# A change to a kernel

A Trainium2 kernel in Tile for eight cores. Each change is traced through the code before it is run; then its result is given, and at the end why.

## The inputs

From the reference program:

~~~python
kernel_name = 'mk_seq_postln_d2_jaxref_r8_389827'
~~~

The reference program's inputs, by name, type and shape, before any split over the cores:

~~~text
L0_attn_x: bfloat16 [8, 256, 128]
L0_attn_wave_w: bfloat16 [16, 128]
L0_attn_wave_b: bfloat16 [16]
L0_attn_kernel_w: bfloat16 [512, 128]
L0_attn_kernel_b: bfloat16 [512]
L0_attn_out_w: bfloat16 [128, 128]
L0_ffn_ln_g: bfloat16 [128]
L0_ffn_ln_b: bfloat16 [128]
L0_ffn_abel_w: bfloat16 [128, 128]
L0_ffn_abel_b: bfloat16 [128]
L0_ffn_gate_w_moe: bfloat16 [128, 8]
L0_ffn_gate_b_moe: bfloat16 [8]
L0_ffn_w1: bfloat16 [8, 128, 512]
L0_ffn_b1: bfloat16 [8, 512]
L0_ffn_w2: bfloat16 [8, 512, 128]
L0_ffn_b2: bfloat16 [8, 128]
L0_ffn_gens: bfloat16 [3, 128, 128]
L0_ffn_mix_w: bfloat16 [256, 1]
L0_ffn_mix_b: bfloat16 [1]
L1_attn_qkv_w: bfloat16 [384, 128]
L1_attn_qkv_b: bfloat16 [384]
L1_attn_proj_w: bfloat16 [128, 128]
L1_attn_proj_b: bfloat16 [128]
L1_ffn_Wg: bfloat16 [128, 8]
L1_ffn_W1: bfloat16 [8, 128, 256]
L1_ffn_W2: bfloat16 [8, 128, 256]
L1_ffn_W3: bfloat16 [8, 256, 128]
~~~

## The kernel

This version passes the check below. Parts that the changes do not touch are left out, as marked.

~~~python
import numpy as np
import ml_dtypes
import concourse.bass as bass
from concourse import mybir
F32 = mybir.dt.float32
F16 = mybir.dt.float16
BF = mybir.dt.bfloat16
I16 = mybir.dt.int16
U32 = mybir.dt.uint32
ALU = mybir.AluOpType
ACT = mybir.ActivationFunctionType
AX = mybir.AxisListType
EPS = 1e-5
SQ = 6
def input_shard_spec():
    return {"L0_attn_x": (("core_a", "core_b", "hbm"), None, None)}
def _tables():
    p = np.arange(128)
    rho = p % 8
    eye = np.eye(128, dtype=np.float32)
    cols = []
    cols.append(-np.stack([p, p + 128], 1).astype(np.float32))
    cols.append(rho[:, None].astype(np.float32))
    le = np.stack([(rho <= s) for s in range(7)], 1).astype(np.float32)
    eq = -np.stack([(rho == s) for s in range(8)], 1).astype(np.float32)
    cols += [le, eq]
    cols.append(np.tile(np.arange(8, dtype=np.float32), (128, 1)))
    cols.append(-np.stack([(p // 16 == h) for h in range(8)], 1).astype(np.float32))
    cols.append(np.full((128, 2), -0.5, np.float32))
    cols.append(np.full((128, 1), 32.0, np.float32))
    cols.append(-np.stack([(p % 32) // 8 == 1, (p % 32) // 8 == 2], 1).astype(np.float32))
    c32 = np.concatenate(cols, 1)
    J = np.zeros((96, 8, 8, 32), np.float32)
    Jc = np.zeros((96, 8, 32), np.float32)
    Jb = np.zeros((96, 8, 64), np.float32)
    sig = np.arange(8)[:, None]
    pp = np.arange(32)[None, :]
    for part in range(3):
        for h in range(8):
            J[part * 8 + h, :, h, :] = 8 * pp + sig
            J[24 + part * 8 + h, :, h, :] = 1.0
            Jc[part * 8 + h, h, :] = 8 * pp[0]
            Jc[48 + part * 8 + h, h, :] = 1.0
            Jb[part * 8 + h, h, :] = 8 * np.arange(64)
            Jb[72 + part * 8 + h, h, :] = 1.0
    l = np.arange(256)
    Q1 = (31 - (l[None, :] // 8) == np.arange(32)[:, None]).astype(np.float32)
    b = ml_dtypes.bfloat16
    J = J.reshape(96, 4, 2, 8, 32).transpose(0, 1, 3, 2, 4)
    JJ = np.concatenate([J.reshape(96, 2048), Jc.reshape(96, 256), Jb.reshape(96, 512)], 1)
    r = np.arange(32)[:, None]
    bb = np.arange(64)[None, :]
    M = np.where(((bb <= r) | (bb >= 33 + r)) & (bb >= 1), 0.0, np.where(bb < 32, -8192.0, 8192.0))
    Q1 = np.concatenate([Q1, np.tile(M[:, None, :], (1, 8, 1)).reshape(32, 512).astype(np.float32)], 1)
    early = np.concatenate([eye.astype(b), np.ascontiguousarray(c32.astype(np.float32)).view(b)], 1)
    return np.ascontiguousarray(early), JJ.astype(b), Q1.astype(b)
def kernel(tc, ins, outs):
    nc = tc.nc
# ... lines 59 to 62 left out
    q1d = nc.inline_tensor(q1n, name="tabq")
    with (
        tc.sbuf_pool(name="wt", bufs=1) as wp,
        tc.sbuf_pool(name="act", bufs=6) as ap_,
        tc.sbuf_pool(name="wk", bufs=3) as wk,
        tc.psum_pool(name="pa", bufs=4) as pA,
# ... lines 69 to 71 left out
    ):
        def A_(shape, dt, name):
            return pA.tile(shape, dt, name=name, tag="A")
        def B_(shape, dt, name):
            return pB.tile(shape, dt, name=name, tag="B")
        def R_(shape, dt, name):
            return pR.tile(shape, dt, name=name, tag="R")
        def C_(shape, dt, name):
            return pC.tile(shape, dt, name=name, tag="C")
        V, S, P, T = nc.vector, nc.scalar, nc.gpsimd, nc.tensor
        def W(shape, dt, name):
            return wp.tile(shape, dt, name=name)
        ones = W([128, 256], BF, "ones")
        V.memset(ones[:], 1.0)
        tl = W([1, 2], F32, "tl")
        S.activation(tl[:, 0:1], ones[0:1, 0:1], ACT.Gelu)
        early = W([128, en.shape[1]], BF, "early")
        nc.scalar.dma_start(out=early, in_=ed[:, :])
# ... lines 90 to 93 left out
        nc.scalar.dma_start(out=wvb[0:1, :], in_=ins["L0_attn_wave_b"][:].rearrange("(a c) -> a c", a=1))
        xb = W([128, 2, 128], BF, "xb")
        nc.sync.dma_start(out=xb[:], in_=ins["L0_attn_x"][0].rearrange("(t p) c -> p t c", p=128))
        kwn = W([128, 4, 128], BF, "kwn")
        nc.sync.dma_start(out=kwn[:], in_=ins["L0_attn_kernel_w"].rearrange("(r p) c -> p r c", p=128))
# ... lines 99 to 102 left out
        nc.sync.dma_start(out=kbn[:], in_=bass.AP(tensor=kb.tensor, offset=0, ap=[[1, 32], [64, 8], [1, 33]]))
        jt = W([96, 2816], BF, "jt")
        nc.sync.dma_start(out=jt[:, 2048:2816], in_=jd[:, 2048:2816])
        nc.sync.dma_start(out=jt[:, 0:2048], in_=jd[:, 0:2048])
        gns = W([128, 3, 128], BF, "gns")
        nc.sync.dma_start(out=gns[:], in_=ins["L0_ffn_gens"].rearrange("g a b -> a g b"))
# ... lines 109 to 123 left out
        c32 = early[:, 128:].bitcast(F32)
        eye16 = W([128, 128], F16, "eye16")
        S.copy(out=eye16[:], in_=eye)
        e32t = W([128, 128], F32, "e32t")
        S.copy(out=e32t[:], in_=eye)
        eye32 = e32t[:]
        o = 0
# ... lines 131 to 138 left out
        lom = c32[:, o + 37:o + 39]
        dle = W([128, 7, 128], F16, "dle")
        deq = W([128, 8, 128], F16, "deq")
        P.tensor_mul(dle[:], eye.unsqueeze(1).to_broadcast([128, 7, 128]), mle.unsqueeze(2).to_broadcast([128, 7, 128]))
        P.tensor_mul(deq[:], eye.unsqueeze(1).to_broadcast([128, 8, 128]), meq.unsqueeze(2).to_broadcast([128, 8, 128]))
        gate = W([128, 8], BF, "gate")
        nc.sync.dma_start(out=gate[:], in_=ins["L0_ffn_gate_w_moe"][:, :])
# ... lines 146 to 180 left out
        P.tensor_copy(out=gate32[:], in_=gate[:])
        wg32 = W([128, 8], F32, "wg32")
        P.tensor_copy(out=wg32[:], in_=wg[:])
        lng32 = W([128, 2], F32, "lng32")
        P.tensor_copy(out=lng32[:], in_=lng[:])
        mixb32 = W([128, 1], F32, "mixb32")
        P.tensor_scalar(out=mixb32[:], in0=mixb[:], scalar1=0.5, scalar2=1.0, op0=ALU.mult, op1=ALU.mult)
# ... lines 188 to 194 left out
        V.tensor_copy(out=xT[:], in_=pt[:])
# ... lines 196 to 202 left out
        V.tensor_copy(out=wvT[:], in_=pt[:])
# ... lines 204 to 208 left out
        def rot_steps():
# ... lines 210 to 216 left out
            gnT = wk.tile([128, 3, 128], BF, name="gnT", tag="gnT")
# ... lines 218 to 221 left out
            for k in range(6, 1, -1):
                gk = wk.tile([128, 3, 128], F16, name="gk", tag="gk")
# ... lines 224 to 229 left out
                if k > 2:
                    w16 = wk.tile([128, 3, 128], F16, name="ew", tag="ew")
                    S.copy(out=w16[:], in_=pe[:])
                    if k == 4:
                        yield
            ex = wk.tile([128, 3, 128], F32, name="ex", tag="ex")
            V.tensor_add(ex[:], pe[:], ga[:])
            yield
            for s in range(SQ + 1):
                e16 = wk.tile([128, 3, 128], F16, name="e16", tag="ew")
                S.copy(out=e16[:], in_=ex[:])
                pf = R_([128, 3, 128], F16, "pf")
                for g in range(3):
                    T.transpose(pf[:, g], e16[:, g], eye16[:])
                eT = wk.tile([128, 3, 128], F16, name="eT", tag="gk")
                S.copy(out=eT[:], in_=pf[:])
                if s == SQ:
                    break
                pe = R_([128, 3, 128], F32, "pe")
                for g in range(3):
                    T.matmul(pe[:, g], lhsT=eT[:, g], rhs=e16[:, g], start=True, stop=True)
                ex2 = wk.tile([128, 3, 128], F32, name="ex", tag="ex")
                V.scalar_tensor_tensor(out=ex2[:], in0=ex[:], scalar=2.0, in1=pe[:], op0=ALU.mult, op1=ALU.add)
                ex = ex2
                yield
            yield
            pe = R_([128, 128], F32, "pe")
            T.matmul(pe[:], lhsT=eT[:, 0], rhs=e16[:, 1], start=True, stop=True)
            f32_ = wk.tile([128, 128], F32, name="f32_", tag="df")
            P.tensor_add(f32_[:], ex[:, 0], ex[:, 1])
            f2 = wk.tile([128, 128], F32, name="f2", tag="xnp")
            V.tensor_add(f2[:], f32_[:], pe[:])
            f16_ = wk.tile([128, 128], F16, name="f16_", tag="ew")
            S.copy(out=f16_[:], in_=f2[:])
            pf = R_([128, 128], F16, "pf")
            T.transpose(pf[:], f16_[:], eye16[:])
            fT = wk.tile([128, 128], F16, name="fT", tag="gk")
            S.copy(out=fT[:], in_=pf[:])
            yield
            pe = R_([128, 128], F32, "pe")
            T.matmul(pe[:], lhsT=fT[:], rhs=e16[:, 2], start=True, stop=True)
            f3 = wk.tile([128, 128], F32, name="f3", tag="df")
# ... lines 272 to 274 left out
            yield
            pf = R_([128, 128], F32, "pf")
            T.transpose(pf[:], rot[:, 0:128], eye32)
            rotT = W([128, 128], F32, "rotT")
            S.copy(out=rotT[:], in_=pf[:])
            pe = R_([128, 1], F32, "pe")
            T.matmul(pe[:], lhsT=rotT[:], rhs=mwn32[:], start=True, stop=True)
            S.copy(out=rot[:, 128:129], in_=pe[:])
        th0 = W([128, 2, 8], F32, "th0")
        th1 = W([128, 2, 8], F32, "th1")
        S.activation(th0[:], pw[:, :, 0::2], ACT.Tanh, scale=0.5)
        S.activation(th1[:], pw[:, :, 1::2], ACT.Tanh)
        kwT = W([128, 8, 64], BF, "kwT")
        pt = B_([128, 4, 128], BF, "pt")
        for r in range(4):
            T.transpose(pt[:, r], kwn[:, r], eye)
        S.copy(out=kwT[:].rearrange("c h b -> c (h b)"), in_=pt[:].rearrange("c a b -> c (a b)"))
        kwd = W([128, 8, 64], F16, "kwd")
        V.memset(kwd[:, :, 0:1], 0.0)
# ... lines 294 to 298 left out
        xoE = W([16, 128], F16, "xoE")
        ka = W([128, 2, 8, 33], F16, "ka")
        dk = W([128, 2, 8, 32], F16, "dk")
        ndk = W([128, 2, 8, 32], F16, "ndk")
        def prep_pk(t):
            pk = (A_ if t == 0 else B_)([128, 8, 33], F32, "pk")
            for qi in range(16):
                q = 16 * t + qi
                T.matmul(pk[:], lhsT=xm[:, q], rhs=kwT[:, :, 31 - q:64 - q], start=(qi == 0), stop=False)
            T.matmul(pk[:], lhsT=q1[:, 128 * t:128 * t + 128], rhs=kbn[:], start=False, stop=True)
            S.copy(out=ka[:, t], in_=pk[:])
            V.tensor_copy(out=kab[:, t], in_=pk[:, :, 0::32])
            V.tensor_sub(dk[:, t], ka[:, t, :, 1:33], ka[:, t, :, 0:32])
        fr = W([128, 2, 8], F32, "fr")
        V.tensor_scalar(out=fr[:], in0=th0[:], scalar1=7.5, scalar2=8.5, op0=ALU.mult, op1=ALU.add)
        vv = W([128, 2, 4, 8], F32, "vv")
        V.reciprocal(out=vv[:, :, 0, :], in_=fr[:])
        t15 = W([128, 2, 8], F32, "t15")
        V.tensor_scalar(out=t15[:], in0=th1[:], scalar1=-1.0, scalar2=15.5, op0=ALU.mult, op1=ALU.add)
        for t in range(2):
            V.scalar_tensor_tensor(out=vv[:, t, 1, :], in0=vv[:, t, 0, :], scalar=nlc[:, t:t + 1], in1=t15[:, t, :], op0=ALU.mult, op1=ALU.add)
        V.scalar_tensor_tensor(out=vv[:, :, 2, :], in0=vv[:, :, 0, :], scalar=rho, in1=vv[:, :, 1, :], op0=ALU.mult, op1=ALU.add)
        t16 = W([128, 2, 8], F32, "t16")
        V.tensor_scalar(out=t16[:], in0=t15[:], scalar1=0.5 - 2.0 ** -18, scalar2=None, op0=ALU.add)
        V.scalar_tensor_tensor(out=vv[:, :, 3, :], in0=vv[:, :, 0, :], scalar=-256.0, in1=t16[:], op0=ALU.mult, op1=ALU.add)
        ss = W([128, 2, 4, 3, 8], BF, "ss")
        r1 = W([128, 2, 4, 8], F32, "r1")
        V.tensor_copy(out=ss[:, :, :, 0, :], in_=vv[:])
        V.tensor_sub(r1[:], vv[:], ss[:, :, :, 0, :])
        V.tensor_copy(out=ss[:, :, :, 1, :], in_=r1[:])
        V.tensor_sub(ss[:, :, :, 2, :], r1[:], ss[:, :, :, 1, :])
        xo = W([128, 2, 8, 128], F16, "xo")
        rs_it = rot_steps()
        def rstep(n=1):
            for _ in range(n):
                next(rs_it, None)
        def prep_xo():
            for k in range(2):
                for hh in range(2):
                    px = A_([128, 512], F32, "px")
                    T.matmul(px[:], lhsT=xTr[:, 4 * k:4 * k + 4, :].rearrange("c s p -> c (s p)"), rhs=owx[:, 4 * hh:4 * hh + 4, :], start=True, stop=True)
                    S.copy(out=xo[:, k, 4 * hh:4 * hh + 4].rearrange("p a b -> p (a b)"), in_=px[:])
            nc.sync.dma_start(out=xoE[0:8, :], in_=xo[0:1, 0])
            nc.sync.dma_start(out=xoE[8:16, :], in_=xo[127:128, 1])
        prep_pk(0)
        sT = W([96, 256], BF, "sT")
        pt = B_([96, 256], BF, "pt")
        for t in range(2):
            T.transpose(pt[:, 128 * t:128 * t + 128], ss[:, t].rearrange("p a b c -> p (a b c)"), eye)
        S.copy(out=sT[:], in_=pt[:])
        fb = W([128, 2, 8, 64], F16, "fb")
        P.tensor_copy(out=fb[:], in_=fr[:].unsqueeze(3).to_broadcast([128, 2, 8, 64]))
        pt = B_([128, 128], BF, "pt")
        T.transpose(pt[:], own[:], eye)
        owT = W([128, 128], BF, "owT")
        S.copy(out=owT[:], in_=pt[:])
        owx = W([128, 8, 128], BF, "owx")
        xTr = W([128, 8, 32], BF, "xTr")
        S.copy(out=xTr[:], in_=xT[:].rearrange("c (p s) -> c s p", s=8))
        P.tensor_mul(owx[:], owT[:].unsqueeze(1).to_broadcast([128, 8, 128]), mhd.unsqueeze(2).to_broadcast([128, 8, 128]))
        rstep()
        kbf = W([32, 8, 64], F16, "kbf")
        P.memset(kbf[:, :, 0:1], 0.0)
        P.tensor_sub(kbf[:, :, 1:64], kbb[:, :, 0:63], kbb[:, :, 1:64])
        u2 = W([128, 2, 2, 8], F32, "u2")
        V.tensor_copy(out=u2[:, :, 0, :], in_=vv[:, :, 1, :])
        V.scalar_tensor_tensor(out=u2[:, :, 1, :], in0=vv[:, :, 0, :], scalar=255.0, in1=vv[:, :, 1, :], op0=ALU.mult, op1=ALU.add)
        n2 = W([128, 2, 2, 8], I16, "n2")
        S.activation(n2[:], u2[:], ACT.Relu)
        n2f = W([128, 2, 2, 8], F32, "n2f")
        V.tensor_scalar(out=n2f[:], in0=n2[:], scalar1=31.0, scalar2=None, op0=ALU.min)
        e2 = W([128, 2, 2, 8], F32, "e2")
        V.tensor_sub(e2[:], n2f[:], u2[:])
        cnt = W([128, 2, 2, 8], F32, "cnt")
        V.scalar_tensor_tensor(out=cnt[:, :, 0, :], in0=e2[:, :, 0, :], scalar=0.0, in1=n2f[:, :, 0, :], op0=ALU.is_lt, op1=ALU.add)
        V.scalar_tensor_tensor(out=cnt[:, :, 1, :], in0=e2[:, :, 1, :], scalar=0.0, in1=n2f[:, :, 1, :], op0=ALU.is_le, op1=ALU.add)
        V.tensor_scalar(out=cnt[:, :, 1, :], in0=cnt[:, :, 1, :], scalar1=-1.0, scalar2=32.0, op0=ALU.mult, op1=ALU.add)
        keep = W([128, 2, 2, 8], F32, "keep")
        V.tensor_scalar(out=keep[:, :, 0, :], in0=e2[:, :, 0, :], scalar1=0.0, scalar2=None, op0=ALU.is_ge)
        V.tensor_scalar(out=keep[:, :, 1, :], in0=e2[:, :, 1, :], scalar1=0.0, scalar2=None, op0=ALU.is_le)
        def prep_nd(t):
            pu = B_([128, 256], F32, "puc")
            T.matmul(pu[:], lhsT=sT[:, 128 * t:128 * t + 128], rhs=jt[:, 2048:2304], start=True, stop=True)
            ncx = wk.tile([128, 256], I16, name="ncx", tag="nt")
            S.activation(ncx[:], pu[:], ACT.Relu)
            ec = wk.tile([128, 256], F16, name="ec", tag="ee")
            V.scalar_tensor_tensor(out=ec[:], in0=ncx[:], scalar=31.0, in1=pu[:], op0=ALU.min, op1=ALU.subtract)
            V.scalar_tensor_tensor(out=ndk[:, t].rearrange("p a b -> p (a b)"), in0=ec[:], scalar=0.0,
                                   in1=dk[:, t].rearrange("p a b -> p (a b)"), op0=ALU.is_lt, op1=ALU.mult)
        def prep_edge(t):
            ts_ = slice(128 * t, 128 * t + 128)
            cn = A_([128, 512], F32, "cn")
            T.matmul(cn[:], lhsT=sT[:, ts_], rhs=jt[:, 2304:2816], start=True, stop=False)
            T.matmul(cn[:], lhsT=q1[:, ts_], rhs=q1[:, 256:768], start=False, stop=True)
            ci = wk.tile([128, 512], I16, name="ci", tag="nt")
            civ = ci[:].rearrange("p (h e b) -> p h e b", h=8, e=2)
            cnv = cn[:].rearrange("p (h e b) -> p h e b", h=8, e=2)
            S.activation(civ[:, :, 0, :], cnv[:, :, 0, :], ACT.Relu)
            S.activation(civ[:, :, 1, :], cnv[:, :, 1, :], ACT.Relu, scale=-1.0, bias=c32t)
            kd = A_([128, 8, 64], F32, "kd")
            T.matmul(kd[:], lhsT=q1[:, ts_], rhs=kbf[:], start=True, stop=False)
            T.matmul(kd[:], lhsT=xT[:, ts_], rhs=kwd[:], start=False, stop=True)
            pr = wk.tile([128, 512], F32, name="pr", tag="pr")
            V.scalar_tensor_tensor(out=pr[:], in0=ci[:], scalar=32.0, in1=kd[:].rearrange("p a b -> p (a b)"), op0=ALU.min, op1=ALU.mult)
            V.tensor_reduce(out=red[:, t], in_=pr[:].rearrange("p (h e b) -> p h e b", h=8, e=2), axis=AX.X, op=ALU.add)
            tm = wk.tile([128, 2, 8], F32, name="tm", tag="tm")
            V.tensor_mul(tm[:, 0], cnt[:, t, 0], kab[:, t, :, 0])
            V.tensor_mul(tm[:, 1], cnt[:, t, 1], kab[:, t, :, 1])
            V.scalar_tensor_tensor(out=edge[:, t, 0], in0=tm[:, 0], scalar=-1.0, in1=red[:, t, :, 0], op0=ALU.mult, op1=ALU.subtract)
            V.tensor_sub(edge[:, t, 1], red[:, t, :, 1], tm[:, 1])
            pt = B_([16, 128], F16, "pt")
            T.transpose(pt[:], edge[:, t].rearrange("p a b -> p (a b)"), eye16[:])
            V.tensor_copy(out=edT[:, ts_], in_=pt[:])
        def stage_edge(t, zp):
            T.matmul(zp, lhsT=edT[:, 128 * t:128 * t + 128], rhs=xoE[:], start=False, stop=True, skip_group_check=True)
        def ln_stats(xr, both):
            st = wk.tile([128, 6], F32, name="st", tag="st")
            mv = wk.tile([128, 2], F32, name="mv", tag="mv")
            V.bn_stats(out=st[:], in_=xr)
            V.bn_aggr(out=mv[:], in_=st[:])
            n = 2 if both else 1
            pv = wk.tile([128, 2], F32, name="pv", tag="pv")
            V.tensor_scalar(out=pv[:, 0:1], in0=mv[:, 1:2], scalar1=EPS, scalar2=None, op0=ALU.add)
            if both:
                V.tensor_scalar(out=pv[:, 1:2], in0=mv[:, 1:2], scalar1=1.0 + EPS, scalar2=EPS * EPS, op0=ALU.mult, op1=ALU.add)
            rs = wk.tile([128, 2], F32, name="rs", tag="rs")
            P.tensor_tensor(out=rs[:, 0:n], in0=pv[:, 0:n], in1=mhalf[:, 0:n], op=ALU.pow)
            return mv, rs
        x1 = W([128, 2, 128], F32, "x1")
        xn16 = W([128, 256], F16, "xn16")
        xn32 = W([128, 256], F32, "xn32")
        def stage_u(t, k):
            ts_ = slice(128 * t, 128 * t + 128)
            uu = []
            for bb in range(2):
                b = 2 * k + bb
                u_ = A_([128, 512], F32, "uu")
                T.matmul(u_[:], lhsT=sT[:, ts_], rhs=jt[:, 512 * b:512 * b + 512], start=True, stop=True)
                uu.append(u_)
            return uu
        def stage_mat(t, k, uu=None):
            ts_ = slice(128 * t, 128 * t + 128)
            am = wk.tile([128, 8, 4, 32], F16, name="am", tag="am")
            if uu is None:
                uu = stage_u(t, k)
            ww = [A_([128, 512], F32, "ww") for _ in range(2)]
            for s4 in range(4):
                s = 4 * k + s4
                wv = ww[s4 // 2][:].rearrange("p (h s q) -> p h s q", h=8, s=2)[:, :, s4 % 2, :]
                T.matmul(wv, lhsT=eye16[:], rhs=ka[:, t, :, 0:32], start=True, stop=False)
                T.matmul(wv, lhsT=(dle[:, s] if s < 7 else eye16[:]), rhs=dk[:, t], start=False, stop=False)
                T.matmul(wv, lhsT=deq[:, s], rhs=ndk[:, t], start=False, stop=True)
            nt = wk.tile([128, 1024], I16, name="nt", tag="nt")
            w16 = wk.tile([128, 1024], F16, name="w16", tag="w16")
            ee = wk.tile([128, 1024], F16, name="ee", tag="ee")
            for bb in range(2):
                sb = slice(512 * bb, 512 * bb + 512)
                S.activation(nt[:, sb], uu[bb][:], ACT.Relu)
                V.scalar_tensor_tensor(out=ee[:, sb], in0=nt[:, sb], scalar=31.0, in1=uu[bb][:], op0=ALU.min, op1=ALU.subtract)
            for bb in range(2):
                S.copy(out=w16[:, 512 * bb:512 * bb + 512], in_=ww[bb][:])
            ea = ee
            V.tensor_scalar(out=ea[:].bitcast(I16), in0=ee[:].bitcast(I16), scalar1=0x7fff, scalar2=None, op0=ALU.bitwise_and)
            dd = wk.tile([128, 2, 512], F16, name="dd", tag="dd")
            V.tensor_mul(dd[:], ea[:].rearrange("p (b x) -> p b x", b=2), fb[:, t].rearrange("p a b -> p (a b)").unsqueeze(1).to_broadcast([128, 2, 512]))
            gg = dd[:].rearrange("p b x -> p (b x)")
            V.tensor_scalar(out=gg, in0=dd[:].rearrange("p b x -> p (b x)"), scalar1=1.0, scalar2=1.0, op0=ALU.min, op1=ALU.subtract)
            V.tensor_mul(am[:].rearrange("p h (b s) q -> p b h (s q)", b=2), gg.rearrange("p (b h x) -> p b h x", b=2, h=8),
                         w16[:].rearrange("p (b h x) -> p b h x", b=2, h=8))
            return am
        def stage_z(t, k, am, zp):
            ec_ = am[:, :, 0, 0] if k == 0 else am[:, :, 3, 31]
            V.tensor_mul(ec_, ec_, keep[:, t, k])
            aps = B_([128, 8, 128], F16, "aps")
            for h in range(8):
                T.transpose(aps[:, h], am[:, h].rearrange("p s q -> p (s q)"), eye16[:])
            aT = wk.tile([128, 8, 128], F16, name="aT", tag="aT")
            S.copy(out=aT[:].rearrange("p a b -> p (a b)"), in_=aps[:].rearrange("p a b -> p (a b)"))
            for h in range(8):
                T.matmul(zp, lhsT=aT[:, h], rhs=xo[:, k, h], start=(k == 0 and h == 0), stop=False, skip_group_check=True)
        def stage_ln(t, zp):
            X_ = R_ if t == 0 else B_
            ts_ = slice(128 * t, 128 * t + 128)
            xr = wk.tile([128, 128], F32, name="xr", tag="xr")
            V.tensor_add(xr[:], zp, xb[:, t])
            mv, rs = ln_stats(xr[:], True)
            xnp = wk.tile([128, 128], F32, name="xnp", tag="xnp")
            V.tensor_scalar(out=xnp[:], in0=xr[:], scalar1=mv[:, 0:1], scalar2=rs[:, 1:2], op0=ALU.subtract, op1=ALU.mult)
            pt = X_([128, 128], F32, "pt")
            T.transpose(pt[:], xnp[:], eye32)
            V.tensor_scalar(out=xn32[:, ts_], in0=pt[:], scalar1=lng32[:, 0:1], scalar2=lng32[:, 1:2], op0=ALU.mult, op1=ALU.add)
            S.activation(xn16[:, ts_], pt[:], ACT.Identity, scale=lng32[:, 0:1], bias=lng32[:, 1:2])
            V.tensor_scalar(out=x1[:, t], in0=xr[:], scalar1=mv[:, 0:1], scalar2=rs[:, 0:1], op0=ALU.subtract, op1=ALU.mult)
        wds = [W([128, 8], F32, "wd%d" % t) for t in range(2)]
        def gating(t, xT32, g32, gb, X_=None):
            pl = (X_ or B_)([128, 8], F32, "pl")
            lg = wk.tile([128, 8], F32, name="lg", tag="lg")
            T.matmul(pl[:], lhsT=xT32[:, 128 * t:128 * t + 128], rhs=g32[:], start=True, stop=True)
            if gb is not None:
                V.tensor_add(lg[:], pl[:], gb[:])
            else:
                V.tensor_copy(out=lg[:], in_=pl[:])
            m8 = wk.tile([128, 8], F32, name="m8", tag="m8")
            i8 = wk.tile([128, 8], U32, name="i8", tag="i8")
            V.max_with_indices(m8[:], i8[:], lg[:])
            i8f = wk.tile([128, 2], F32, name="i8f", tag="i8f")
            d = wk.tile([128, 1], F32, name="d", tag="d")
            V.tensor_sub(d[:], m8[:, 0:1], m8[:, 1:2])
            th = wk.tile([128, 1], F32, name="th", tag="th")
            S.activation(th[:], d[:], ACT.Tanh, scale=0.5)
            V.tensor_copy(out=i8f[:], in_=i8[:, 0:2])
            w12 = wk.tile([128, 2], F32, name="w12", tag="w12")
            V.tensor_scalar(out=w12[:, 0:1], in0=th[:], scalar1=0.5, scalar2=0.5, op0=ALU.mult, op1=ALU.add)
            V.tensor_scalar(out=w12[:, 1:2], in0=th[:], scalar1=-0.5, scalar2=0.5, op0=ALU.mult, op1=ALU.add)
            oh = wk.tile([128, 2, 8], F32, name="oh", tag="oh")
            for j in range(2):
                V.tensor_scalar(out=oh[:, j], in0=io8, scalar1=i8f[:, j:j + 1], scalar2=w12[:, j:j + 1], op0=ALU.is_equal, op1=ALU.mult)
            V.tensor_add(wds[t][:], oh[:, 0], oh[:, 1])
        w1v = w1s[:].rearrange("c e (p k) -> c e k p", k=4)
        b1v = b1s.rearrange("c e (p k) -> c e k p", k=4)
        def up0(t, e2):
            ts_ = slice(128 * t, 128 * t + 128)
            hs = ap_.tile([128, 2, 4, 128], F16, name="hs", tag="hs")
            for ee_ in range(2):
                ph = A_([128, 512], F32, "ph")
                e = 2 * e2 + ee_
                for k in range(4):
                    pv_ = ph[:, 128 * k:128 * k + 128]
                    T.matmul(pv_, lhsT=w1v[:, e, k, :], rhs=xn16[:, ts_], start=True, stop=False)
                    T.matmul(pv_, lhsT=b1v[:, e, k, :], rhs=ones[:, 0:128], start=False, stop=True)
                S.activation(hs[:, ee_].rearrange("p k q -> p (k q)"), ph[:], ACT.Gelu)
            return hs
        def accum(t, e, ps, init, macc):
            if e == 0 and init is None:
                V.tensor_scalar(out=macc, in0=ps, scalar1=wds[t][:, 0:1], scalar2=None, op0=ALU.mult)
            else:
                V.scalar_tensor_tensor(out=macc, in0=ps, scalar=wds[t][:, e:e + 1], in1=(init if e == 0 else macc), op0=ALU.mult, op1=ALU.add)
        macc = W([128, 2, 128], F32, "macc")
        def down0(t, e2, hs):
            pp = A_([128, 2, 128], F32, "dn")
            for ee_ in range(2):
                e = 2 * e2 + ee_
                ps = pp[:, ee_]
                for k in range(4):
                    T.matmul(ps, lhsT=hs[:, ee_, k], rhs=w2s[:, e, k], start=(k == 0), stop=False, skip_group_check=True)
                T.matmul(ps, lhsT=ones[:, 0:128], rhs=b2s[:, e], start=False, stop=True, skip_group_check=True)
            for ee_ in range(2):
                accum(t, 2 * e2 + ee_, pp[:, ee_], None, macc[:, t])
        ab = W([128, 2, 128], F32, "ab")
        xa = W([128, 2, 128], F32, "xa")
        sab = W([128, 2], F32, "sab")
        def abel(t):
            pa = B_([128, 128], F32, "pab")
            T.matmul(pa[:], lhsT=xn16[:, 128 * t:128 * t + 128], rhs=abw[:], start=True, stop=False)
            T.matmul(pa[:], lhsT=ones[:, 0:128], rhs=abb, start=False, stop=True)
            S.activation(ab[:, t], pa[:], ACT.Gelu)
            jk = wk.tile([128, 128], F32, name="jk", tag="jk")
            V.scalar_tensor_tensor(out=jk[:], in0=ab[:, t], scalar=1.0, in1=mwa[:], op0=ALU.mult, op1=ALU.mult, accum_out=sab[:, t:t + 1])
            V.scalar_tensor_tensor(out=xa[:, t], in0=x1[:, t], scalar=2.0, in1=ab[:, t], op0=ALU.mult, op1=ALU.add)
        x2 = W([128, 2, 128], F32, "x2")
        x2T = W([128, 2, 256], F16, "x2T")
        def mix(t):
            ts_ = slice(128 * t, 128 * t + 128)
            pt = B_([128, 128], F32, "pt")
            T.transpose(pt[:], macc[:, t], eye32)
            mT = wk.tile([128, 128], F32, name="mT", tag="oT")
            S.copy(out=mT[:], in_=pt[:])
            pn = B_([128, 129], F32, "pn")
            T.matmul(pn[:], lhsT=mT[:], rhs=rot[:], start=True, stop=True)
            sm = wk.tile([128, 1], F32, name="sm", tag="sm")
            V.tensor_add(sm[:], pn[:, 128:129], sab[:, t:t + 1])
            th = wk.tile([128, 1], F32, name="th", tag="th")
# ... lines 571 to 573 left out
            df = wk.tile([128, 128], F32, name="df", tag="df")
            V.tensor_sub(df[:], pn[:, 0:128], ab[:, t])
            g = wk.tile([128, 1], F32, name="g", tag="d")
            V.tensor_scalar(out=g[:], in0=th[:], scalar1=0.5, scalar2=0.5, op0=ALU.mult, op1=ALU.add)
            xr = wk.tile([128, 128], F32, name="xr", tag="xr")
            V.scalar_tensor_tensor(out=xr[:], in0=df[:], scalar=g[:], in1=xa[:, t], op0=ALU.mult, op1=ALU.add)
            mv, rs = ln_stats(xr[:], False)
            V.tensor_scalar(out=x2[:, t], in0=xr[:], scalar1=mv[:, 0:1], scalar2=rs[:, 0:1], op0=ALU.subtract, op1=ALU.mult)
            pt = B_([128, 128], F32, "pt")
            T.transpose(pt[:], x2[:, t], eye32)
            S.copy(out=x2T[:, 0, ts_], in_=pt[:])
            V.tensor_sub(x2T[:, 1, ts_], pt[:], x2T[:, 0, ts_])
        acc = C_([128, 2, 128], F32, "acc")
        uu00 = stage_u(0, 0)
        prep_nd(0)
        m00 = stage_mat(0, 0, uu00)
        prep_pk(1)
        rstep()
        zp0 = acc[:, 0]
        prep_xo()
        prep_nd(1)
        rstep()
        m01 = stage_mat(0, 1)
        stage_z(0, 0, m00, zp0)
        rstep()
        m10 = stage_mat(1, 0)
        prep_edge(0)
        stage_z(0, 1, m01, zp0)
        stage_edge(0, zp0)
        rstep()
        zp1 = acc[:, 1]
        m11 = stage_mat(1, 1)
        prep_edge(1)
        stage_ln(0, zp0)
        stage_z(1, 0, m10, zp1)
        rstep()
        gating(0, xn32, gate32, gateb, R_)
        stage_z(1, 1, m11, zp1)
        stage_edge(1, zp1)
        rstep()
        for c4 in range(4):
            P.memset(bz[:, 1408 * c4:1408 * c4 + 1408], 0.0)
        nc.sync.dma_start(out=b1s[0:1], in_=ins["L0_ffn_b1"][:, :].rearrange("(a e) f -> a e f", a=1))
        nc.sync.dma_start(out=abb[0:1, :], in_=ins["L0_ffn_abel_b"][:].rearrange("(a c) -> a c", a=1))
        nc.sync.dma_start(out=b2s[0:1], in_=ins["L0_ffn_b2"][:, :].rearrange("(a e) f -> a e f", a=1))
        nc.sync.dma_start(out=qvb[0:1, :], in_=ins["L1_attn_qkv_b"][256:384].rearrange("(a c) -> a c", a=1))
        nc.sync.dma_start(out=prb[0:1, :], in_=ins["L1_attn_proj_b"][:].rearrange("(a c) -> a c", a=1))
        qs = W([128, 4, 256], F16, "qs")
        qm = W([128, 4, 256], F16, "qm")
        ks = W([128, 4, 256], F16, "ks")
        va = W([128, 2, 16, 17], F16, "va")
        P.memset(va[:], 1.0)
        mx = W([128, 2, 4, 4, 32], F16, "mx")
        P.memset(mx[:], 0.0)
        x3 = W([128, 2, 128], F32, "x3")
        x3T16 = W([128, 256], F16, "x3T16")
        x3T32 = W([128, 256], F32, "x3T32")
        def qkv(t):
            ts_ = slice(128 * t, 128 * t + 128)
            hi = wk.tile([128, 1024], F16, name="hi", tag="g2")
            for r in (1, 0):
                pq = A_([128, 512], F32, "pq")
                for g in range(4):
                    o_ = pq[:, 128 * g:128 * g + 128]
                    for hl in range(2):
                        T.matmul(o_, lhsT=qkT[:, r, g], rhs=x2T[:, hl, ts_], start=(hl == 0), stop=False)
                    T.matmul(o_, lhsT=qkb[:, r, g], rhs=ones[:, 0:128], start=False, stop=True)
                S.copy(out=hi[:, 512 * r:512 * r + 512], in_=pq[:])
                V.scalar_tensor_tensor(out=(qs if r == 0 else ks)[:, :, ts_], in0=hi[:, 512 * r:512 * r + 512].rearrange("p (g q) -> p g q", g=4), scalar=lom[:, r:r + 1],
                                       in1=pq[:].rearrange("p (g q) -> p g q", g=4), op0=ALU.mult, op1=ALU.add)
            pv_ = B_([128, 128], F32, "pv")
            for hl in range(2):
                T.matmul(pv_[:], lhsT=x2T[:, hl, ts_], rhs=vwT[:], start=(hl == 0), stop=False)
            T.matmul(pv_[:], lhsT=ones[:, 0:128], rhs=qvb, start=False, stop=True)
            S.copy(out=va[:, t, :, 0:8], in_=pv_[:].rearrange("p (h d) -> p h d", h=16))
            V.tensor_sub(va[:, t, :, 8:16], pv_[:].rearrange("p (h d) -> p h d", h=16), va[:, t, :, 0:8])
        mxp = W([128, 2, 2, 4, 4], F16, "mxp")
        def rowmax_part(t, kt):
            ts_ = slice(128 * t, 128 * t + 128)
            for i in range(4):
                sl = slice(32 * i, 32 * i + 32)
                psc = B_([128, 4, 128], F32, "psc")
                for g in range(4):
                    T.matmul(psc[:, g], lhsT=qs[sl, g, ts_], rhs=ks[sl, g, 128 * kt:128 * kt + 128], start=True, stop=True)
                V.tensor_reduce(out=mxp[:, t, kt, :, i:i + 1], in_=psc[:], axis=AX.X, op=ALU.max, negate=True)
        def rowmax(t):
            ts_ = slice(128 * t, 128 * t + 128)
            V.tensor_tensor(out=mx[:, t, :, :, 24:25].rearrange("p g i o -> p g (i o)"), in0=mxp[:, t, 0], in1=mxp[:, t, 1], op=ALU.min)
            pm = B_([128, 4, 128], F16, "pm")
            for g in range(4):
                T.transpose(pm[:, g], mx[:, t, g].rearrange("p a b -> p (a b)"), eye16[:])
            V.tensor_add(qm[:, :, ts_], pm[:], qs[:, :, ts_])
        def att(t):
            ts_ = slice(128 * t, 128 * t + 128)
            po = R_([128, 16, 17], F32, "po")
            for i in range(4):
                sl = slice(32 * i, 32 * i + 32)
                pe_ = wk.tile([128, 4, 2, 128], F16, name="pex", tag="g2")
                for g2 in range(2):
# ... lines 673 to 682 left out
            if t == 1:
                S.activation(tl[:, 0:1], pe_[0:1, 3, 1, 0:1], ACT.Silu)
            return po
        def proj(t, po):
            ts_ = slice(128 * t, 128 * t + 128)
            rc = wk.tile([128, 16, 1], F32, name="rc", tag="rc")
            V.reciprocal(out=rc[:], in_=po[:, :, 16:17])
            ol = wk.tile([128, 16, 8], F32, name="ol", tag="jk")
            V.tensor_copy(out=ol[:], in_=po[:, :, 8:16])
            V.tensor_add(ol[:], ol[:], po[:, :, 0:8])
            oo = wk.tile([128, 16, 8], F32, name="oo", tag="oo")
            V.tensor_mul(oo[:], ol[:], rc[:].to_broadcast([128, 16, 8]))
            pt = B_([128, 128], F32, "pt")
            T.transpose(pt[:], oo[:].rearrange("p h d -> p (h d)"), eye32)
            oT = wk.tile([128, 128], F32, name="oT", tag="oT")
            V.tensor_copy(out=oT[:], in_=pt[:])
            pp = B_([128, 128], F32, "pp")
            T.matmul(pp[:], lhsT=oT[:], rhs=prT[:], start=True, stop=False)
            T.matmul(pp[:], lhsT=ones[:, 0:128], rhs=prb, start=False, stop=True)
            xr = wk.tile([128, 128], F32, name="xr", tag="xr")
            V.tensor_add(xr[:], pp[:], x2[:, t])
            mv, rs = ln_stats(xr[:], False)
            V.tensor_scalar(out=x3[:, t], in0=xr[:], scalar1=mv[:, 0:1], scalar2=rs[:, 0:1], op0=ALU.subtract, op1=ALU.mult)
            pt = B_([128, 128], F32, "pt")
            T.transpose(pt[:], x3[:, t], eye32)
            V.tensor_copy(out=x3T32[:, ts_], in_=pt[:])
            S.copy(out=x3T16[:, ts_], in_=pt[:])
        m1v = m1s[:].rearrange("c e (p k) -> c e k p", k=2)
        m2v = m2s[:].rearrange("c e (p k) -> c e k p", k=2)
        def up1(t, e2):
            ts_ = slice(128 * t, 128 * t + 128)
            ph = A_([128, 512], F32, "ph1")
            pg = A_([128, 512], F32, "pg1")
# ... lines 716 to 721 left out
            sl_ = wk.tile([128, 512], F16, name="sl", tag="ee")
            S.activation(sl_[:], ph[:], ACT.Silu)
            sg = ap_.tile([128, 2, 2, 128], F16, name="sg", tag="hs")
            V.tensor_mul(sg[:].rearrange("p e k q -> p (e k q)"), pg[:], sl_[:])
            return sg
        def down1(t, e2, sg):
            pp = (C_ if e2 % 2 == 0 else R_)([128, 2, 128], F32, "dn")
            for ee_ in range(2):
                e = 2 * e2 + ee_
                ps = pp[:, ee_]
                for k in range(2):
                    T.matmul(ps, lhsT=sg[:, ee_, k], rhs=m3s[:, e, k], start=(k == 0), stop=(k == 1), skip_group_check=True)
            for ee_ in range(2):
                accum(t, 2 * e2 + ee_, pp[:, ee_], x3[:, t], macc[:, t])
        mine = W([128, 2, 128], BF, "mine")
        def fin(t):
            mv, rs = ln_stats(macc[:, t], False)
            V.tensor_scalar(out=mine[:, t], in0=macc[:, t], scalar1=mv[:, 0:1], scalar2=rs[:, 0:1], op0=ALU.subtract, op1=ALU.mult)
        h00 = up0(0, 0)
# ... lines 741 to 769 left out
        V.tensor_copy(out=vwT[:], in_=pt[:, 2])
        V.tensor_copy(out=prT[:], in_=pt[:, 3])
# ... lines 772 to 830 left out
~~~

## The check

Each version is built for the chip and then run in the instruction-level simulator with its race detector on. The run must end, and the outputs must be finite and agree with the reference within bounds. A version can fail by a data race, a semaphore race, a deadlock, NaN or inf, wrong values, a read of memory that it has not written, or a refusal by the build. The simulator fills memory that was never written with NaN and refuses most reads of bytes that still belong to an earlier tile. Tile gives a tile its slot at its first write; tiles of one tag take their slots in the order in which the code first writes them, while other ready work may be reordered; a deadlock over slots is found when the kernel is built.

## Change 1, to the kernel above

~~~diff
--- before.py
+++ after.py
@@ -11,6 +11,7 @@
 ACT = mybir.ActivationFunctionType
 AX = mybir.AxisListType
 EPS = 1e-5
+IF_ENG = (mybir.EngineType.PE, mybir.EngineType.Activation, mybir.EngineType.DVE)
 SQ = 6
 def input_shard_spec():
     return {"L0_attn_x": (("core_a", "core_b", "hbm"), None, None)}
@@ -360,6 +361,15 @@
         kbf = W([32, 8, 64], F16, "kbf")
         P.memset(kbf[:, :, 0:1], 0.0)
         P.tensor_sub(kbf[:, :, 1:64], kbb[:, :, 0:63], kbb[:, :, 1:64])
+        fl = W([128, 17], BF, "fl")
+        V.tensor_scalar(out=fl[:, 0:16], in0=fr[:].rearrange("p t h -> p (t h)"), scalar1=2.0, scalar2=None, op0=ALU.is_lt)
+        V.tensor_reduce(out=fl[:, 16:17], in_=fl[:, 0:16], axis=AX.X, op=ALU.max)
+        pf = B_([1, 1], F32, "pfl")
+        T.matmul(pf[:], lhsT=fl[:, 16:17], rhs=ones[:, 0:1], start=True, stop=True)
+        fli = W([1, 1], mybir.dt.int32, "fli")
+        V.tensor_copy(out=fli[:], in_=pf[:])
+        xres = W([128, 2, 128], F32, "xres")
+        P.tensor_copy(out=xres[:], in_=xb[:])
         u2 = W([128, 2, 2, 8], F32, "u2")
         V.tensor_copy(out=u2[:, :, 0, :], in_=vv[:, :, 1, :])
         V.scalar_tensor_tensor(out=u2[:, :, 1, :], in0=vv[:, :, 0, :], scalar=255.0, in1=vv[:, :, 1, :], op0=ALU.mult, op1=ALU.add)
@@ -436,18 +446,21 @@
                 T.matmul(u_[:], lhsT=sT[:, ts_], rhs=jt[:, 512 * b:512 * b + 512], start=True, stop=True)
                 uu.append(u_)
             return uu
+        def stage_wb(t, k, bb, nd, ww):
+            for s2 in range(2):
+                s = 4 * k + 2 * bb + s2
+                wv = ww[:].rearrange("p (h s q) -> p h s q", h=8, s=2)[:, :, s2, :]
+                T.matmul(wv, lhsT=eye16[:], rhs=ka[:, t, :, 0:32], start=True, stop=False)
+                T.matmul(wv, lhsT=(dle[:, s] if s < 7 else eye16[:]), rhs=dk[:, t], start=False, stop=False)
+                T.matmul(wv, lhsT=deq[:, s], rhs=nd, start=False, stop=True)
         def stage_mat(t, k, uu=None):
             ts_ = slice(128 * t, 128 * t + 128)
             am = wk.tile([128, 8, 4, 32], F16, name="am", tag="am")
             if uu is None:
                 uu = stage_u(t, k)
             ww = [A_([128, 512], F32, "ww") for _ in range(2)]
-            for s4 in range(4):
-                s = 4 * k + s4
-                wv = ww[s4 // 2][:].rearrange("p (h s q) -> p h s q", h=8, s=2)[:, :, s4 % 2, :]
-                T.matmul(wv, lhsT=eye16[:], rhs=ka[:, t, :, 0:32], start=True, stop=False)
-                T.matmul(wv, lhsT=(dle[:, s] if s < 7 else eye16[:]), rhs=dk[:, t], start=False, stop=False)
-                T.matmul(wv, lhsT=deq[:, s], rhs=ndk[:, t], start=False, stop=True)
+            for bb in range(2):
+                stage_wb(t, k, bb, ndk[:, t], ww[bb])
             nt = wk.tile([128, 1024], I16, name="nt", tag="nt")
             w16 = wk.tile([128, 1024], F16, name="w16", tag="w16")
             ee = wk.tile([128, 1024], F16, name="ee", tag="ee")
@@ -476,11 +489,55 @@
             S.copy(out=aT[:].rearrange("p a b -> p (a b)"), in_=aps[:].rearrange("p a b -> p (a b)"))
             for h in range(8):
                 T.matmul(zp, lhsT=aT[:, h], rhs=xo[:, k, h], start=(k == 0 and h == 0), stop=False, skip_group_check=True)
+        def close_taps():
+            rv = nc.values_load(fli[0:1, 0:1], min_val=0, max_val=128, engines=IF_ENG)
+            with tc.If(rv > 0):
+                for t in range(2):
+                    ts_ = slice(128 * t, 128 * t + 128)
+                    pk_ = ap_.tile([128, 1024], F16, name="sl0", tag="hs")
+                    nd2 = pk_[:, 0:256].rearrange("p (h x) -> p h x", h=8)
+                    nt = pk_[:, 512:1024].bitcast(I16)
+                    V.tensor_sub(nd2, dk[:, t], ndk[:, t])
+                    fbt = fb[:, t].rearrange("p a b -> p (a b)")
+                    for k in range(2):
+                        am = ap_.tile([128, 8, 4, 32], F16, name="sl1", tag="hs")
+                        for bb in range(2):
+                            b = 2 * k + bb
+                            wk_ = ap_.tile([128, 1024], F16, name="sl2", tag="hs")
+                            ee = wk_[:, 0:512]
+                            dd = wk_[:, 512:1024]
+                            uu = R_([128, 512], F32, "uu2")
+                            T.matmul(uu[:], lhsT=sT[:, ts_], rhs=jt[:, 512 * b:512 * b + 512], start=True, stop=True)
+                            S.activation(nt, uu[:], ACT.Relu)
+                            V.scalar_tensor_tensor(out=ee, in0=nt, scalar=31.0, in1=uu[:], op0=ALU.min, op1=ALU.subtract)
+                            V.tensor_scalar(out=ee.bitcast(I16), in0=ee.bitcast(I16), scalar1=0x7fff, scalar2=None, op0=ALU.bitwise_and)
+                            V.scalar_tensor_tensor(out=dd, in0=ee, scalar=1.0, in1=fbt, op0=ALU.subtract, op1=ALU.mult)
+                            V.tensor_scalar(out=dd, in0=dd, scalar1=1.0, scalar2=0.0, op0=ALU.add, op1=ALU.max)
+                            V.scalar_tensor_tensor(out=dd, in0=uu[:], scalar=0.0, in1=dd, op0=ALU.is_ge, op1=ALU.mult)
+                            V.scalar_tensor_tensor(out=dd, in0=uu[:], scalar=31.0, in1=dd, op0=ALU.is_le, op1=ALU.mult)
+                            ww = R_([128, 512], F32, "ww2")
+                            stage_wb(t, k, bb, nd2, ww)
+                            V.scalar_tensor_tensor(out=am[:, :, 2 * bb:2 * bb + 2, :].rearrange("p h s q -> p h (s q)"),
+                                                   in0=dd.rearrange("p (h x) -> p h x", h=8), scalar=-1.0,
+                                                   in1=ww[:].rearrange("p (h x) -> p h x", h=8), op0=ALU.mult, op1=ALU.mult)
+                        ec_ = am[:, :, 0, 0] if k == 0 else am[:, :, 3, 31]
+                        kp = wk.tile([128, 8], F32, name="kp", tag="kp")
+                        V.tensor_scalar(out=kp[:], in0=keep[:, t, k], scalar1=-1.0, scalar2=1.0, op0=ALU.mult, op1=ALU.add)
+                        V.tensor_mul(ec_, ec_, kp[:])
+                        aps = R_([128, 8, 128], F16, "aps2")
+                        for h in range(8):
+                            T.transpose(aps[:, h], am[:, h].rearrange("p s q -> p (s q)"), eye16[:])
+                        aT = ap_.tile([128, 8, 128], F16, name="sl3", tag="hs")
+                        S.copy(out=aT[:].rearrange("p a b -> p (a b)"), in_=aps[:].rearrange("p a b -> p (a b)"))
+                        z2 = R_([128, 128], F32, "z2")
+                        for h in range(8):
+                            T.matmul(z2[:], lhsT=aT[:, h], rhs=xo[:, k, h], start=(h == 0), stop=(h == 7))
+                        V.tensor_add(xres[:, t], xres[:, t], z2[:])
         def stage_ln(t, zp):
             X_ = R_ if t == 0 else B_
             ts_ = slice(128 * t, 128 * t + 128)
             xr = wk.tile([128, 128], F32, name="xr", tag="xr")
-            V.tensor_add(xr[:], zp, xb[:, t])
+            V.tensor_add(xr[:], zp, xres[:, t])
             mv, rs = ln_stats(xr[:], True)
             xnp = wk.tile([128, 128], F32, name="xnp", tag="xnp")
             V.tensor_scalar(out=xnp[:], in0=xr[:], scalar1=mv[:, 0:1], scalar2=rs[:, 1:2], op0=ALU.subtract, op1=ALU.mult)
@@ -604,6 +661,7 @@
         zp1 = acc[:, 1]
         m11 = stage_mat(1, 1)
         prep_edge(1)
+        close_taps()
         stage_ln(0, zp0)
         stage_z(1, 0, m10, zp1)
         rstep()
~~~

### Trace

1. Hunks in order.
- `IF_ENG`: a tuple of PE, Activation and DVE.
- Flag: `fl` [128,17] BF, a [1,1] PSUM tile on tag "B", `fli` [1,1] int32, and `xres` [128,2,128] F32 copied from `xb` on gpsimd.
- `stage_wb`: the twelve `ww` matmuls of `stage_mat` moved into a function, with operand `nd`.
- `close_taps`: a register load, a `tc.If`, tiles on `ap_` tag "hs", PSUM tag "R" and new `wk` tag "kp"; it adds to `xres`.
- `stage_ln` reads `xres[:, t]` in place of `xb[:, t]`.
- The call sits after `prep_edge(1)` and before `stage_ln(0, zp0)`.

2. Flag. `fr` is 7.5·tanh+8.5, between 1 and 16, and it is written before this point. `is_lt` 2.0 gives 0 or 1, exact in BF. The reduce is a max into column 16, outside its input columns 0 to 15. The matmul contracts 128 partitions of `fl[:, 16:17]` with `ones[:, 0:1]`, giving a count from 0 to 128 at [0,0]. DVE copies PSUM to `fli`, and `max_val=128` covers it. `ones` is filled by `V.memset`. The "B" tile is consumed by that copy alone, so its slot comes back.

3. `stage_wb` in `stage_mat`. The old loop with s4 = 0..3 used `ww[s4 // 2]`, half `s4 % 2`, s = 4k+s4. The new one has bb = 0,1 and s2 = 0,1 with s = 4k+2bb+s2, half s2. For k=1, bb=1, s2=1, s=7 and `eye16` replaces `dle`, as before. Start flags come in the same order. This part is an identity.

4. Engines inside the branch. Only `V`, `S` and `T` appear; there is no `P` and no DMA, and `stage_wb` uses only `T`. These are the three of `IF_ENG`, so each participating engine has the register. `fli` is a Tile tile, and its producer is a DVE copy tracked as a dependency for the loads.

5. PSUM tag "R": could two live tiles exceed the slots, the pool size being in left-out lines? Take one slot. Trip t=0, k=0, bb=0: `uu` is written by the matmul, read by the activation, by the subtract, then by the `is_ge` and `is_le` instructions. The last of these precedes `ww`'s first write in `stage_wb`. `ww` ends with the `am` write. For bb=1 the same holds, then `aps2` is read by the copy to `aT`, then `z2` by the add. At no point are two live. `rot_steps` is a generator on the same tag; at its printed yields each `pe` or `pf` has already been read (`V.tensor_add(ex...)` before a yield, `ex2` before a yield). One slot therefore suffices from the printed lines. The partly left-out rot lines around k=4 show `S.copy(out=w16[:], in_=pe[:])` before the yield.

6. SBUF tag "hs", six slots of 2048 B. The new tiles are each 1024 F16 elements, 2048 B, equal to `hs`. First writes at t=0: `pk_` (nd2), the bb=0 `wk_`, `am`, the bb=1 `wk_`, `aT`; for k=1: `wk_`, `am`, `wk_`, `aT`. `pk_` lives through both k. The seventh written tile is k=1's `am`. Would it be forced onto `pk_`'s slot? Tile allocates from a pool of free slots; by then both k=0 `wk_` tiles are finished with and can be released. Live at most are `pk_`, `am`, two `wk_` and `aT`: five. At t=1 the old `pk_` is dead. `up0` first writes its `hs` tiles after the block. No cycle arises.

7. Are all read bytes written? `nd2` covers columns 0:256 and `nt` columns 512:1024 of `pk_`; columns 256:512 are not read. `ee` and `dd` are whole halves of `wk_`. `am` gets s slices 0:2 and 2:4 over bb, hence all four. `dk`, `ndk`, `xo`, `sT`, `keep` and `fb` for both t are written by `prep_pk(1)`, `prep_nd(1)`, `prep_xo` and the earlier code. `xres` is whole after its copy from `xb`, branch taken or not.

8. Operand rules. Each DVE instruction with a PSUM operand has one: `nt` with `uu`, `uu` with `dd`, `dd` with `ww`, `xres` with `z2`. The PSUM page of the Trainium skill allows at most one tensor input from PSUM to a VectorE instruction. Matmul outputs are at most 512 fp32, one 2 KiB bank; `aps2` is 8×128×2 = 2048 B. `z2` has start on h=0, stop on h=7 and no other group in its bank. The bitcasts keep 2-byte width. In-place `dd` maps each element to itself, so no shifted overlap occurs.

9. Numbers. The existing weight is max(0, 1−fr·|n−u|) for the nearest n, stored negative. The new one is max(0, (|e|−1)·fr+1) = max(0, 1−fr·(1−|e|)), the other neighbour. For u=−5, e=5 the value is large, but `is_ge` 0 multiplies it by zero; u above 31 is zeroed by `is_le`. At fr=1.5, e=0.5, it is 0.25; at fr=2 it is 0, which fits the threshold. A third neighbour cannot arise with fr≥1. The finite range stays far below F16's limit (about 287·16).

10. Bin and sign. `ndk` is `dk` where the nearest n lies below u. For rho==s the old value is ka+dk−ndk; the other neighbour lies on the opposite side, so ka+dk−(dk−ndk) is its value, which `nd2` gives. At e=0 the weight is at most 0. The corner mask `keep` becomes 1−keep, since the other neighbour lies inside exactly when the nearest does not; at equality the weight is again zero. The old `am` is negative weight times `ww`; the new one uses scalar −1.0, the same sign, against the same `xo`. The layout of `dd` (h, s2, q) matches `ww` and `fbt` at 64 per head. The sum reaches `xr` through `xres`.

11. Space and ordering. SBUF growth is 1024 B for `xres` plus small tiles ("kp" 3×32 B, `fl`, `fli`); no sum can be formed from the printed lines. `stage_ln(0)` and the later t=1 layer norm read `xres` after the conditional adds, as tracked tiles.

12. Forecast: the version should pass. The riskiest new access is the chain of tiles on tag "R" within the branch; it is closed by `uu`'s last read, the `is_le` instruction, standing before `stage_wb(t, k, bb, nd2, ww)`. The remaining doubt is how the builder treats tiles first written inside an If.

Verdict before the run: it passes the check (chance of passing: 77 in 100).

### Result

The version passed the check.

## Why change 1 passed

A near version deadlocked:

~~~text
concourse.bass_interp.DeadlockException: Deadlock detected!
Tile am2_754 (needed by I-732, BassTileConditionalBlock from kernel.py::494) is waiting for a slot of tag 'am' of pool 'wk' (bufs=3); only 2 of that tag's slots are held (by am_579, am_667), but this control-flow block can't start until as many are free as its body uses.
If the tiles on a line above must be live at the same time, raise bufs= for their tag or give some of them another tag.
Core 0, ins I-993, InstTensorTensor from kernel.py::538 deadlocked waiting for instruction I-862, InstTensorTensor from kernel.py::533 to complete in instruction I-993
[cut]
~~~

From that version to this one (the hunks that bear on the fault; 2 others are left out):

~~~diff
--- before.py
+++ after.py
@@ -493,43 +493,45 @@
             rv = nc.values_load(fli[0:1, 0:1], min_val=0, max_val=128, engines=IF_ENG)
             with tc.If(rv > 0):
-                z2 = R_([128, 2, 128], F32, "z2")
                 for t in range(2):
                     ts_ = slice(128 * t, 128 * t + 128)
-                    nd2 = wk.tile([128, 8, 32], F16, name="nd2", tag="aT")
-                    V.tensor_sub(nd2[:], dk[:, t], ndk[:, t])
+                    pk_ = ap_.tile([128, 1024], F16, name="sl0", tag="hs")
+                    nd2 = pk_[:, 0:256].rearrange("p (h x) -> p h x", h=8)
+                    nt = pk_[:, 512:1024].bitcast(I16)
+                    V.tensor_sub(nd2, dk[:, t], ndk[:, t])
+                    fbt = fb[:, t].rearrange("p a b -> p (a b)")
                     for k in range(2):
-                        uu = stage_u(t, k)
-                        ww = stage_w(t, k, nd2[:])
-                        am = wk.tile([128, 8, 4, 32], F16, name="am2", tag="am")
-                        nt = wk.tile([128, 1024], I16, name="nt", tag="nt")
-                        w16 = wk.tile([128, 1024], F16, name="w16", tag="w16")
-                        ee = wk.tile([128, 1024], F16, name="ee", tag="ee")
-                        dd = wk.tile([128, 1024], F16, name="dd", tag="dd")
-                        fbt = fb[:, t].rearrange("p a b -> p (a b)")
+                        am = ap_.tile([128, 8, 4, 32], F16, name="sl1", tag="hs")
                         for bb in range(2):
-                            sb = slice(512 * bb, 512 * bb + 512)
-                            S.activation(nt[:, sb], uu[bb][:], ACT.Relu)
-                            S.copy(out=w16[:, sb], in_=ww[bb][:])
-                            V.scalar_tensor_tensor(out=ee[:, sb], in0=nt[:, sb], scalar=31.0, in1=uu[bb][:], op0=ALU.min, op1=ALU.subtract)
-                            V.tensor_scalar(out=ee[:, sb].bitcast(I16), in0=ee[:, sb].bitcast(I16), scalar1=0x7fff, scalar2=None, op0=ALU.bitwise_and)
-                            V.scalar_tensor_tensor(out=dd[:, sb], in0=ee[:, sb], scalar=1.0, in1=fbt, op0=ALU.subtract, op1=ALU.mult)
-                            V.tensor_scalar(out=dd[:, sb], in0=dd[:, sb], scalar1=1.0, scalar2=0.0, op0=ALU.add, op1=ALU.max)
-                            V.scalar_tensor_tensor(out=dd[:, sb], in0=uu[bb][:], scalar=0.0, in1=dd[:, sb], op0=ALU.is_ge, op1=ALU.mult)
-                            V.scalar_tensor_tensor(out=dd[:, sb], in0=uu[bb][:], scalar=31.0, in1=dd[:, sb], op0=ALU.is_le, op1=ALU.mult)
+                            b = 2 * k + bb
+                            wk_ = ap_.tile([128, 1024], F16, name="sl2", tag="hs")
+                            ee = wk_[:, 0:512]
+                            dd = wk_[:, 512:1024]
+                            uu = R_([128, 512], F32, "uu2")
+                            T.matmul(uu[:], lhsT=sT[:, ts_], rhs=jt[:, 512 * b:512 * b + 512], start=True, stop=True)
+                            S.activation(nt, uu[:], ACT.Relu)
+                            V.scalar_tensor_tensor(out=ee, in0=nt, scalar=31.0, in1=uu[:], op0=ALU.min, op1=ALU.subtract)
+                            V.tensor_scalar(out=ee.bitcast(I16), in0=ee.bitcast(I16), scalar1=0x7fff, scalar2=None, op0=ALU.bitwise_and)
+                            V.scalar_tensor_tensor(out=dd, in0=ee, scalar=1.0, in1=fbt, op0=ALU.subtract, op1=ALU.mult)
+                            V.tensor_scalar(out=dd, in0=dd, scalar1=1.0, scalar2=0.0, op0=ALU.add, op1=ALU.max)
+                            V.scalar_tensor_tensor(out=dd, in0=uu[:], scalar=0.0, in1=dd, op0=ALU.is_ge, op1=ALU.mult)
+                            V.scalar_tensor_tensor(out=dd, in0=uu[:], scalar=31.0, in1=dd, op0=ALU.is_le, op1=ALU.mult)
+                            ww = R_([128, 512], F32, "ww2")
+                            stage_wb(t, k, bb, nd2, ww)
                             V.scalar_tensor_tensor(out=am[:, :, 2 * bb:2 * bb + 2, :].rearrange("p h s q -> p h (s q)"),
-                                                   in0=dd[:, sb].rearrange("p (h x) -> p h x", h=8), scalar=-1.0,
-                                                   in1=w16[:, sb].rearrange("p (h x) -> p h x", h=8), op0=ALU.mult, op1=ALU.mult)
+                                                   in0=dd.rearrange("p (h x) -> p h x", h=8), scalar=-1.0,
+                                                   in1=ww[:].rearrange("p (h x) -> p h x", h=8), op0=ALU.mult, op1=ALU.mult)
                         ec_ = am[:, :, 0, 0] if k == 0 else am[:, :, 3, 31]
-                        kp = wk.tile([128, 8], F32, name="kp", tag="lg")
+                        kp = wk.tile([128, 8], F32, name="kp", tag="kp")
                         V.tensor_scalar(out=kp[:], in0=keep[:, t, k], scalar1=-1.0, scalar2=1.0, op0=ALU.mult, op1=ALU.add)
                         V.tensor_mul(ec_, ec_, kp[:])
-                        aps = B_([128, 8, 128], F16, "aps")
+                        aps = R_([128, 8, 128], F16, "aps2")
                         for h in range(8):
                             T.transpose(aps[:, h], am[:, h].rearrange("p s q -> p (s q)"), eye16[:])
-                        aT = wk.tile([128, 8, 128], F16, name="aT", tag="aT")
+                        aT = ap_.tile([128, 8, 128], F16, name="sl3", tag="hs")
                         S.copy(out=aT[:].rearrange("p a b -> p (a b)"), in_=aps[:].rearrange("p a b -> p (a b)"))
+                        z2 = R_([128, 128], F32, "z2")
                         for h in range(8):
-                            T.matmul(z2[:, t], lhsT=aT[:, h], rhs=xo[:, k, h], start=(k == 0 and h == 0), stop=(k == 1 and h == 7))
-                    V.tensor_add(xres[:, t], xres[:, t], z2[:, t])
+                            T.matmul(z2[:], lhsT=aT[:, h], rhs=xo[:, k, h], start=(h == 0), stop=(h == 7))
+                        V.tensor_add(xres[:, t], xres[:, t], z2[:])
         def stage_ln(t, zp):
             X_ = R_ if t == 0 else B_
~~~

The likeliest break was slot supply at the `tc.If`. The rule comes from the near version's message: a control-flow block "can't start until as many are free as its body uses", tag by tag.

At the call, `m10` and `m11` are live, since `stage_z(1, 0, m10, zp1)` and `stage_z(1, 1, m11, zp1)` come later. They are likely `am_579` and `am_667`. Tag `am` has three slots, so one was free. The near body took `am2` from that tag on all four (t, k) trips; that it needed more than one free slot is inferred from the refusal.

The passing body takes `am` by `ap_.tile([128, 8, 4, 32], F16, name="sl1", tag="hs")`. That tag has six slots, and `up0` and `up1` first write it after the block, so no printed earlier tile holds one. `pk_`, `wk_` and `aT` use it too. `kp` gets its own tag. The block's PSUM tiles all use tag "R"; the rot tiles whose lines are printed are read before their yield. The size of that pool is left out. The message names only `am`; whether the other tags would have blocked is not run.

On a chip. No chip run of this version is shown, and a pass in the simulator leaves that open.

The trace in hindsight. Step 6 decided it, by "`up0` first writes its `hs` tiles after the block". It did not state the rule that slots must be free before the block starts, and never noted that `m10` and `m11` stay live across it; step 12 named the "R" chain inside the branch instead.

Step 6 also says "Live at most are `pk_`, `am`, two `wk_` and `aT`: five". In code order at most three are live: `pk_`, `am` and one `wk_`, then `pk_`, `am` or `aT`. The miscount did no harm here, but a count of live tiles is not the test at the block's entry: in code order the near body held one `am2` at a time, one slot was free, and it was still refused. Nor is it the plain number of tiles, since the passing body writes eighteen `hs` tiles on six slots. Step 5's "One slot therefore suffices" rests in part on the same kind of live count within the branch, which alone does not show that the block could start; what bears on the start is its other part, that the rot tiles on the tag have been read at their printed yields.

Step 5 rested partly on left-out lines: the "R" pool size and parts of `rot_steps`. The pass settles the doubt over tiles first written inside the If, for the tags used here.

To carry over. When code with its own tiles is put inside a `tc.If`, check for each tag which tiles stay live across the block, because by the message the block waits at entry for as many free slots as its body uses.
